# A change to a kernel

A Trainium2 kernel in Tile. Each change is traced through the code before it is run; then its result is given, and at the end why.

## The inputs

From the reference program:

~~~python
kernel_name = 'mk_conv_preact_d2_conv_nhwc256_1cafa3'
def setup_inputs(seed: int = 0):
    np.random.seed(seed)
    _w = jnp.asarray
    def _rec_inputs():
        import jax
        import jax.numpy as jnp
        _gk = jax.random.key(seed)
        x = -0.0003929 + 0.9999 * jax.random.normal(jax.random.fold_in(_gk, 1), (16, 64, 64, 256), jnp.float32)
        return x
    x = _rec_inputs()
    def _L0_conv_setup():
        import jax, jax.numpy as jnp
        import numpy as np
        HEADS = 8
        DIM_HEAD = 32
        SCALE = DIM_HEAD ** (-0.5)
        key = jax.random.key(seed)
        k1, k2, k3 = jax.random.split(key, 3)
        B, H, W, C = (16, 64, 64, 256)
        hidden = HEADS * DIM_HEAD
        x = jax.random.normal(k1, (B, H, W, C), dtype=jnp.float32)
        w_qkv = jax.random.normal(k2, (C, 3 * hidden), dtype=jnp.float32) * (1.0 / np.sqrt(C))
        w_out = jax.random.normal(k3, (hidden, C), dtype=jnp.float32) * (1.0 / np.sqrt(hidden))
        return {'x': x, 'w_qkv': w_qkv, 'w_out': w_out}
    _L0_conv_all = _L0_conv_setup()
    _L0_conv_in = {k: v for k, v in _L0_conv_all.items() if k in ('w_qkv', 'w_out', )}
    del _L0_conv_all
    def _L1_conv_setup():
        import jax, jax.numpy as jnp
        import numpy as np
        KSZ = 7
        HEADS, HS = (8, 32)
        F = HEADS * HS
        def _unfold(x, k):
            p = (k - 1) // 2
            B, H, W, C = x.shape
            xp = jnp.pad(x, ((0, 0), (p, p), (p, p), (0, 0)))
            pats = [xp[:, i:i + H, j:j + W, :] for i in range(k) for j in range(k)]
            return jnp.stack(pats, axis=-1)
        key = jax.random.key(seed)
        ks = jax.random.split(key, 8)
        B, H, W, C = (2, 64, 64, 256)
        s = 1.0 / np.sqrt(C).astype(np.float32)
        return {'x': jax.random.normal(ks[0], (B, H, W, C), jnp.float32), 'Wq': jax.random.normal(ks[1], (C, F), jnp.float32) * s, 'bq': jnp.zeros((F,), jnp.float32), 'Wk': jax.random.normal(ks[2], (C, F), jnp.float32) * s, 'bk': jnp.zeros((F,), jnp.float32), 'Wv': jax.random.normal(ks[3], (C, F), jnp.float32) * s, 'bv': jnp.zeros((F,), jnp.float32), 'emb0': jax.random.normal(ks[4], (F // 2, KSZ, 1), jnp.float32), 'emb1': jax.random.normal(ks[5], (F // 2, 1, KSZ), jnp.float32)}
    _L1_conv_all = _L1_conv_setup()
    _L1_conv_in = {k: v for k, v in _L1_conv_all.items() if k in ('Wq', 'bq', 'Wk', 'bk', 'Wv', 'bv', 'emb0', 'emb1', )}
    del _L1_conv_all
    return {
        "x": x,
        "L0_conv_w_qkv": _L0_conv_in["w_qkv"],
        "L0_conv_w_out": _L0_conv_in["w_out"],
        "L1_conv_Wq": _L1_conv_in["Wq"],
        "L1_conv_bq": _L1_conv_in["bq"],
        "L1_conv_Wk": _L1_conv_in["Wk"],
        "L1_conv_bk": _L1_conv_in["bk"],
        "L1_conv_Wv": _L1_conv_in["Wv"],
        "L1_conv_bv": _L1_conv_in["bv"],
        "L1_conv_emb0": _L1_conv_in["emb0"],
        "L1_conv_emb1": _L1_conv_in["emb1"],
    }
~~~

## The kernel

This version passes the check below. Parts that the changes do not touch are left out, as marked.

~~~python
from contextlib import ExitStack
import numpy as np
import concourse.bass as bass
import concourse.tile as tile
from concourse import mybir
from concourse._compat import with_exitstack
from concourse.masks import make_identity
F32 = mybir.dt.float32
BF16 = mybir.dt.bfloat16
I32 = mybir.dt.int32
AF = mybir.ActivationFunctionType
ALU = mybir.AluOpType
AX = mybir.AxisListType
PSUM = bass.MemoryType.PSUM
DRAM = bass.MemoryType.DRAM
P = 128
W = 64
C = 256
HEADS, HD = 8, 32
NS = 8
NT = W * W
KS, PAD = 7, 3
WP = 72
NB = WP // 8
WIN = 8 + 2 * PAD
NCH = WIN // 2 * WIN
RING = 16
SLOTS = 2 * RING + KS - 1
BIG = 1e30
SCALE = HD**-0.5
ORDERED = {mybir.EngineType.PE, mybir.EngineType.Activation, mybir.EngineType.DVE, mybir.EngineType.SP}
# ... lines 32 to 41 stand in the diff
C_COLS = 768
def shape_constants():
    p = np.arange(P)
    c = np.zeros((P, C_COLS), np.float32)
    c[:, C_GRP : C_GRP + P] = (p[:, None] // 8 == p[None, :] // 8) / 8.0
    slot = p % 64
    r = np.arange(RING)
    off = (slot[:, None] - r[None, :]) % RING
    for hg in range(2):
        dyn = (slot >= 32 + 16 * hg) & (slot < 48 + 16 * hg)
        sel = (off[:, :, None] == np.arange(KS)) & dyn[:, None, None]
        c[:, C_DSEL + 112 * hg : C_DSEL + 112 * (hg + 1)] = sel.reshape(P, -1)
        c[:, C_RING + 16 * hg : C_RING + 16 * (hg + 1)] = np.where(dyn[:, None] & (off >= KS), -BIG, 0)
        stat = (slot >= 32) & ~dyn
        far = (slot[:, None] - np.arange(W)[None, :]) % RING >= KS
        c[:, C_STAT + 64 * hg : C_STAT + 64 * (hg + 1)] = np.where(stat[:, None] & far, -BIG, 0)
    for pl in range(2):
        head = 2 * pl + p // 64
        c[:, C_HSEL + 128 * pl : C_HSEL + 128 * (pl + 1)] = p[:, None] // HD == head[None, :]
    rr, cc = np.divmod(np.arange(WP * WP), WP)
# ... lines 62 to 70 stand in the diff
        self.tc, self.nc, self.cp, self.io = tc, nc, cp, io
        cpk = io["cpk"]
        def tile_of(shape, name):
            return cp.tile(shape, F32, tag=name, name=name)
        self.ident = ident = tile_of([P, P], "ident")
        make_identity(nc, ident)
        self.grp = tile_of([P, P], "grp")
        nc.sync.dma_start(self.grp, cpk[:, C_GRP : C_GRP + P])
        self.wqkv_sb = tile_of([P, 2, 3 * C], "wqkv")
        self.wout_sb = tile_of([P, 2, C], "wout")
        for dst, src in ((self.wqkv_sb, "w_qkv"), (self.wout_sb, "w_out")):
            nc.sync.dma_start(dst, io[src].rearrange("(k p) f -> p k f", p=P))
        self.bk_sb = tile_of([P, 2], "bk")
        nc.sync.dma_start(self.bk_sb, io["bk"].rearrange("(k p) -> p k", p=P), allow_slow_non_contiguous=True)
        self.bv_sb = tile_of([P, C], "bv")
        nc.sync.dma_start(self.bv_sb, io["bv"].partition_broadcast(P))
        self.ctx_bd = [tile_of([P, P], f"ctxbd{i}") for i in range(2)]
        self.blockdiag = tile_of([P, P], "blockdiag")
        nc.gpsimd.memset(self.blockdiag, 0.0)
        for h in range(4):
# ... lines 91 to 111 stand in the diff
                    nc.vector.tensor_copy(emb_bd[rows, hg, :KS, h], emb_sb[rows, hg])
                emb = emb_bd[:, hg].rearrange("p a b -> p (a b)")
                pt = psum(f"wqT{hg}")
                for k in range(2):
                    nc.tensor.transpose(pt[:, k * P : (k + 1) * P], wq_sb[:, k, hg * P : (hg + 1) * P], self.ident)
                nc.vector.tensor_copy(wqT[:, hg], pt[:, :C])
                for k in range(2):
                    pe = psum(f"we{hg}{k}")
                    nc.tensor.matmul(pe[:, :32], wqT[:, hg, k * P : (k + 1) * P], emb, start=True, stop=True)
                    nc.vector.tensor_copy(self.wpos[:, k, 32 * hg : 32 * hg + 32], pe[:, :32])
                pb = psum(f"be{hg}")
                nc.tensor.matmul(pb[:32, :1], emb, self.biases[:, 2 + hg : 3 + hg], start=True, stop=True)
                for a in range(2):
                    p0 = 64 * a + 32 * hg
                    nc.vector.tensor_copy(self.biases[p0 : p0 + 32, 4:5], pb[:32, :1])
    def residues(self, psum):
        tc, nc, cp, io, ident = self.tc, self.nc, self.cp, self.io, self.ident
        cpk = io["cpk"]
        def tile_of(shape, name):
            return cp.tile(shape, F32, tag=name, name=name)
        self.wk_sb = tile_of([P, 2, C], "wk")
        self.wv_sb = tile_of([P, 2, C], "wv")
        for dst, src in ((self.wk_sb, "wk"), (self.wv_sb, "wv")):
# ... lines 135 to 141 left out
        with tc.tile_pool(name="setup", bufs=1) as sp:
            wq_sb = sp.tile([P, 2, C], F32, tag="wq", name="wq_sb")
# ... lines 144 to 150 left out
            emb_sb = sp.tile([P, 2, KS], F32, tag="emb", name="emb_sb")
            nc.sync.dma_start(emb_sb[:, 0], io["emb0"].rearrange("p a b -> p (a b)"))
            nc.sync.dma_start(emb_sb[:, 1], io["emb1"].rearrange("p a b -> p (a b)"))
            emb_bd = sp.tile([P, 2, 4, KS], F32, tag="embbd", name="emb_bd")
# ... lines 155 to 157 left out
            wqT = sp.tile([P, 2, C], F32, tag="wqT", name="wqT")
# ... lines 159 to 194 left out
                    be = sp.tile([P, KS], F32, tag="be", name=f"be{hg}{pl}_sb")
# ... lines 196 to 215 left out
        for _ in self.group_steps(stats, eps, small, psum, name, result):
# ... lines 217 to 229 left out
        mean = small.tile([P, 2], F32, tag="gnm", name=f"gnm{name}")
# ... lines 231 to 240 left out
        rstd = small.tile([P, 2], F32, tag="gnr", name=f"gnr{name}")
# ... lines 242 to 256 left out
        for hg in range(2):
# ... lines 258 to 265 left out
        for hg in range(2):
# ... lines 267 to 275 left out
        for hg in range(2):
            nc.vector.tensor_tensor(self.ctx_bd[hg], pxs[hg][:, :P], self.blockdiag, ALU.mult)
        for hg in range(2):
# ... lines 279 to 296 left out
    def values(self, s, xn, pv, v4):
        nc = self.nc
        pv = pv.rearrange("p a (t c) -> p (a t) c", c=C)
        for t in range(4):
            n0 = s * 512 + t * P
            for k in range(2):
                nc.tensor.matmul(pv[:, t], xn[:, k, n0 : n0 + P], self.wv_sb[:, k], start=(k == 0), stop=(k == 1))
        v4 = v4.rearrange("p (t c) -> p t c", c=C)
        nc.vector.tensor_tensor(v4, pv, self.bv_sb.unsqueeze(1).to_broadcast([P, 4, C]), ALU.add)
        return v4
def attention_fast(tc, io, ok):
    nc = tc.nc
    with ExitStack() as ctx:
        cp = ctx.enter_context(tc.tile_pool(name="cp", bufs=1))
        ps = ctx.enter_context(tc.tile_pool(name="ps", bufs=1, space=PSUM))
        double = [ps.tile([P, 2, 512], F32, tag=f"pd{i}", name=f"pd{i}") for i in range(2)]
        single = [ps.tile([P, 512], F32, tag=f"ps{i}", name=f"ps{i}") for i in range(4)]
        turn = [0, 0]
        def psum2():
            turn[0] += 1
            return double[turn[0] % 2]
# ... lines 318 to 358 stand in the diff
        wk = w2
        bias = cp.tile([P, 5], F32, tag="bias", name="bias")
        bv = cp.tile([P, C], F32, tag="bvn", name="bvn")
        ones = cp.tile([P, HD], F32, tag="ones", name="ones")
        nc.gpsimd.memset(ones, 1.0)
        zb = cp.tile([P, P], BF16, tag="zb", name="zb")
        nc.gpsimd.memset(zb, 0.0)
        tops = cp.tile([P, 32], F32, tag="tops", name="tops")
        others = cp.tile([P, 32], F32, tag="others", name="others")
        nc.gpsimd.memset(tops, 0.0)
        nc.gpsimd.memset(others, 0.0)
        work = ctx.enter_context(tc.tile_pool(name="work", bufs=4))
        tail = ctx.enter_context(tc.tile_pool(name="tail", bufs=1))
        sums = ctx.enter_context(tc.tile_pool(name="sums", bufs=3))
        vwin = ctx.enter_context(tc.tile_pool(name="vwin", bufs=2))
        small = ctx.enter_context(tc.tile_pool(name="small", bufs=2))
        def work_tile(name):
            return work.tile([P, 1024], F32, tag="work", name=name)
        def window(name):
            return vwin.tile([P, 2 * NB * P], F32, tag="vw", name=name)
        def watch(total, x, w):
            nc.gpsimd.tensor_tensor(total[:, :w], total[:, :w], x, ALU.add)
        def strip(s):
            return slice(s * 512, (s + 1) * 512)
        def halves(b):
            return [img[0][0], img[1][b % 2]], [img[0][1], img[1][1 - b % 2]]
        def load_half(b, k):
            x = halves(b)[0][k]
            for s in ORDER:
                nc.sync.dma_start(x[:, strip(s)], xc[b, :, k, strip(s)])
        def load_tokens(b, q):
            t = window(f"xtok{b}_{q}")[:, : 8 * (C + 1)].rearrange("p (t c) -> p t c", c=C + 1)
# ... lines 391 to 393 left out
        def strip_stats(st, x, k, s):
            nc.vector.bn_stats(st[:, k, s], x[k][:, strip(s)])
        def stats_tile(name):
            return small.tile([P, 2, NS, 6], F32, tag="st", bufs=1, name=name)
        def normalise(xn, x, mean, rstd, s):
# ... lines 399 to 415 stand in the diff
            def first(p):
                return ORDER[p // 2] * 512 + (p % 2) * 2 * P
            def queries_keys(p):
                ps = psum2()
                for t in range(2):
                    n0 = first(p) + t * P
                    for k in range(2):
                        nc.tensor.matmul(
                            ps[:, t], xn[k][:, n0 : n0 + P], n.wqkv_sb[:, k, : 2 * C], start=(k == 0), stop=(k == 1)
                        )
                e = work_tile(f"eq{b}_{p}").rearrange("p (t c) -> p t c", t=2)
# ... lines 427 to 446 left out
            def transposed(p):
# ... lines 448 to 453 left out
                dst = qq[:, :, first(p) : first(p) + 2 * P]
                src = pt.rearrange("p (g c) -> p g c", g=2)
                if p % 2:
                    nc.scalar.copy(dst, src)
                else:
                    nc.vector.tensor_copy(dst, src)
            for p in range(16 + 1):
                if p < 16:
# ... lines 462 to 467 stand in the diff
                    context(p - 1)
                    if p % 4 == 0 and p // 4 + 1 < 4:
                        xtok[p // 4 + 1] = load_tokens(b, p // 4 + 1)
                if p >= 2:
                    transposed(p - 2)
            r = small.tile([P, 2, 1], F32, tag="krz", name=f"krz{b}")
            z = small.tile([P, 2, 1], F32, tag="kz", name=f"kz{b}")
            cc = work_tile(f"cc{b}")[:, : 2 * C].rearrange("p (a c) -> p a c", c=C)
            for hg in range(2):
                nc.vector.reciprocal(r[:, hg], pc[hg][:, C : C + 1])
                nc.vector.scalar_tensor_tensor(cc[:, hg], pc[hg][:, :C], r[:, hg], mu, ALU.mult, ALU.subtract)
            transposed(15)
            cT = work_tile(f"cT{b}")[:, :512].rearrange("p (a c) -> p a c", c=P)
            n.output_weights(cc, rstd, bank, cT, w2, f"{b}")
            for hg in range(2):
                nc.vector.tensor_copy(z[:, hg], pc[hg][:, C : C + 1])
            watch(tops, r.rearrange("p a b -> p (a b)"), 2)
            watch(others, z.rearrange("p a b -> p (a b)"), 2)
# ... lines 486 to 505 stand in the diff
        def scale(to, w, rstd):
            for k in range(2):
                nc.vector.tensor_scalar(to[:, k], w[:, k], rstd[:, k : k + 1], None, ALU.mult)
        def fold_bias(mean, weights, columns, psum):
            for i in columns:
                for a in range(2):
                    half = slice(64 * a, 64 * a + 64)
                    for k in range(2):
                        w = weights[:, k] if i == 4 else weights[:, k, P * (i % 2) + 64 * a : P * (i % 2) + 64 * a + 64]
                        nc.tensor.matmul(psum[half, i : i + 1], w, mean[:, k : k + 1], start=(k == 0), stop=(k == 1))
            span = slice(columns[0], columns[-1] + 1)
            nc.vector.tensor_tensor(bias[:, span], n.biases[:, span], psum[:, span], ALU.subtract)
        def evacuate(i, dst, src, bias):
            if i:
                nc.scalar.activation(dst, src, AF.Identity, bias=bias)
            else:
                nc.vector.tensor_scalar(dst, src, bias, None, ALU.add)
        def placed(a, hg):
            return a.rearrange("p (r w) -> p r w", w=W) if hg == 0 else a.rearrange("p (w r) -> p r w", r=W)
        def positional_products(i, x, pair):
            for k in range(2):
                for a in range(2):
                    nc.tensor.matmul(
                        single[i][64 * a : 64 * a + 64],
                        wpos[:, k],
                        x[k][:, strip(pair[a])],
                        start=(k == 0),
                        stop=(k == 1),
                    )
        def positional(i, pair):
            for a in range(2):
                for hg in range(2):
                    rows = slice(64 * a + 32 * hg, 64 * a + 32 * hg + 32)
# ... lines 539 to 553 stand in the diff
                p0 = 64 * (h % 2) + 32
                row = pos[hg][0, RING, h]
                src = bass.AP(row.tensor, row.offset, [[4 * W, RING], [SLOTS * 4 * W, W], [1, W]])
                nc.sync.dma_start(qq[p0 + RING * hg : p0 + RING * hg + RING, h // 2], src)
                nc.sync.dma_start(qq[p0 + RING * (1 - hg) : p0 + RING * (1 - hg) + RING, h // 2], io["ring"])
        def values(b, s, x):
            pv, _ = banks()
            v4 = work_tile(f"v4_{b}_{s}").rearrange("p (t c) -> p t c", c=C)
            for i in range(2):
                pi = pv[i].rearrange("p (t c) -> p t c", c=C)
                for t in range(2):
                    n0 = s * 512 + (2 * i + t) * P
                    for k in range(2):
                        nc.tensor.matmul(pi[:, t], x[k][:, n0 : n0 + P], wv[:, k], start=(k == 0), stop=(k == 1))
            for i in range(2):
# ... lines 569 to 588 stand in the diff
                    for a in range(2):
                        for k in range(2):
                            nc.tensor.matmul(
                                ps[a],
                                wgt[:, k, hg * P : (hg + 1) * P],
                                x[k][:, strip(pair[a])],
                                start=(k == 0),
                                stop=(k == 1),
                            )
                    for a in range(2):
                        for h in range(4):
                            rows = slice(h * HD, (h + 1) * HD)
                            d0 = 64 * (h % 2)
                            for u, p0, m, w, view in pieces(pair[a]):
                                src = view(ps[a][rows])
                                if what:
# ... lines 605 to 621 stand in the diff
            def by_row(a):
                return a.rearrange("p (r w) -> p r w", w=16) if hg == 0 else a.rearrange("p (w r) -> p r w", r=16)
            def moved(a):
                return a if hg == 0 else a.rearrange("p r w -> p w r")
            def rows_of(a, r0, r1):
                if hg == 0:
                    return a.rearrange("p (h n) -> p h n", h=4)[:, :, 16 * r0 : 16 * r1]
                return a.rearrange("p (x r) -> p x r", r=16)[:, :, r0:r1]
            def scores(t, c):
                ps = psum2()
                lo, hi = span(c)
                r0, r1 = lo - 8 * c + 2 * PAD, hi - 8 * c + 2 * PAD
                for pl in range(2):
                    for e, u, w0, w1 in ((0, 2 * t, 0, 10), (1, 2 * t + 1, 0, 16), (0, 2 * t + 2, 10, 16)):
                        for ab in range(2):
                            rows = slice(64 * ab, 64 * ab + 64)
# ... lines 638 to 669 left out
            def weighted(t, c, e, z, vw):
# ... lines 671 to 692 left out
                for i in range(2):
                    a, m = max(lo, 32 * i), min(hi, 32 * i + 32)
                    for h in range(4 if a < m else 0):
# ... lines 696 to 698 left out
                        else:
                            src = z[:, x0, 16 * (a - lo) : 16 * (m - lo)]
# ... lines 701 to 707 left out
            def finish(t):
# ... lines 709 to 718 left out
                watch(others, rc[:, 0], 32)
                watch(tops, rc[:, 1], 32)
                rz = r.rearrange("p (r j w) -> p j r w", j=2, w=8)
                pv = pv.rearrange("p j (r w) -> p j r w", w=8) if hg == 0 else pv.rearrange("p j (w r) -> p j r w", w=8)
                for j in range(2):
                    nc.vector.tensor_tensor(pv[:, j], pv[:, j], rz[:, j], ALU.mult)
                    add = pv[:, j]
                    w0 = 16 * t + 8 * j
                    for s in (2 * t + j, (2 * t + j + 1) % NS):
                        for _, p0, m, w, view in pieces(s):
# ... lines 729 to 735 stand in the diff
                new = None
                if step < len(groups):
                    i, g = groups[step]
                    new = (i, g, [])
                    for c in range(2 * g, min(2 * g + 2, NB)):
# ... lines 741 to 746 stand in the diff
                    i, g, es = held
                    for c, e, z in es:
                        weighted(UNITS[i], c, e, z, vw[i])
                    if g == 4:
                        vw.pop(i)
                        if i + 2 < 4:
                            vw[i + 2] = load_window(b, hg, UNITS[i + 2])
# ... lines 754 to 783 stand in the diff
                pairs = [ORDER[i : i + 2] for i in range(0, NS, 2)]
                positional_products(0, x, pairs[0])
                pb = bank("fold")
                fold_bias(mean, wpos, (4,), pb)
                scale(wv, wv, rstd)
# ... lines 789 to 792 left out
                pv = bank("foldv")
# ... lines 794 to 799 left out
                for i, s in enumerate(KEYED):
                    values(b, s, x)
                    if i == 1:
                        scale(wk, wk, rstd)
                        scale(wq, wq, rstd)
                    if i == 3:
                        load_rings(0)
                pb = bank("fold2")
                fold_bias(mean, wk, (0, 1), pb)
# ... lines 809 to 818 stand in the diff
                    for s in ((3,), (4, 5), (6, 7), (1, 2, 0))[i]:
                        nc.sync.dma_start(out[b, :, hg, strip(s)], y[hg][:, strip(s)])
                def between0(i, g):
                    if more and i == 0 and g == 0:
                        load_weights(wv, "wv")
                    if g == 4:
# ... lines 825 to 838 stand in the diff
                    if g == 4:
                        if more and i >= 2:
                            xtok[i - 2] = load_tokens(b + 1, i - 2)
# ... lines 842 to 847 stand in the diff
                    if i == 2 and g == 0:
                        steps = n.group_steps(st, 1e-5, small, next_bank, f"0_{b + 1}", gn)
                    if i == 2 and g < 3:
# ... lines 851 to 857 stand in the diff
                nc.vector.tensor_reduce(m[:, i : i + 1], total, AX.X, ALU.add)
            nc.vector.tensor_reduce(m[:, 3:4], m[:, :3], AX.X, ALU.add)
            pm = bank("range_t")
            nc.tensor.transpose(pm[:1, :P], m[:, 3:4], n.ident)
            worst = small.tile([1, 1], F32, tag="worst", name="worst")
            nc.vector.tensor_reduce(worst, pm[:1, :P], AX.X, ALU.add)
            nc.vector.tensor_scalar(ok, worst, 1e30, None, ALU.is_le)
def attention_general(tc, io):
    nc = tc.nc
    with ExitStack() as ctx:
        cp = ctx.enter_context(tc.tile_pool(name="gcp", bufs=1))
# ... lines 869 to 879 left out
        kaug = [cp.tile([P, WP, WP], F32, tag=f"kaug{i}", name=f"kaug{i}") for i in range(2)]
# ... lines 881 to 884 left out
        xc, xt, out, v = io["xc"], io["xt"], io["out"], io["vimg"]
        with tc.tile_pool(name="gzeros", bufs=1) as zp:
            zero = zp.tile([WP, WP * C // 4], F32, tag="zero", name="gzero")
# ... lines 888 to 890 left out
        B = xc.shape[0]
        x = cp.tile([P, 2, NT], F32, tag="gx", name="gx")
        xn = cp.tile([P, 2, NT], F32, tag="gxn", name="gxn")
        qk = cp.tile([P, 2, NT], F32, tag="gqk", name="gqk")
        w2 = cp.tile([P, 2, C], F32, tag="gw2", name="gw2")
        work = ctx.enter_context(tc.tile_pool(name="gwork", bufs=4))
        win = ctx.enter_context(tc.tile_pool(name="gwin", bufs=1))
        tok = ctx.enter_context(tc.tile_pool(name="gtok", bufs=1))
        small = ctx.enter_context(tc.tile_pool(name="gsmall", bufs=2))
        def work_tile(name):
            return work.tile([P, 1024], F32, tag="work", name=name)
        def strip(s):
            return slice(s * 512, (s + 1) * 512)
        def group_norm(eps, name):
            st = small.tile([P, 2, NS, 6], F32, tag="st", name=f"gst{name}")
# ... lines 906 to 908 left out
            mean, rstd = n.group_stats(st, eps, small, psum_o, f"g{name}")
# ... lines 910 to 913 left out
        def regroup(back):
            for k in range(2):
                t = xn[:, k]
                flat, strips = (x[:, k], t) if back else (t, x[:, k])
                flat = flat.rearrange("p (r m d) -> p r m d", m=RING, d=4)
                for u in range(NB):
                    if 0 < u < NB - 1:
                        part = strips[:, strip(u)].rearrange("p (r w) -> p r w", w=8)
                        w0 = 8 * u - PAD
                        spans = [(w0, 8)] if u % 2 else [(w0, PAD), (w0 + PAD, 8 - PAD)]
                        for w, m in spans:
                            a = flat[:, :, w % RING : w % RING + m, w // RING]
# ... lines 926 to 935 stand in the diff
            for s in range(NS):
                nc.sync.dma_start(x[:, :, strip(s)], src[:, :, strip(s)])
            mean, rstd = group_norm(1e-5, "0")
            mu = n.spread(mean, psum_o, small, "g")
            rz = []
            for hg in range(2):
                kt = qk[:, hg]
                km = small.tile([P, NS], F32, tag="km", name=f"gkm{hg}")
                for s in range(NS):
                    pk = psum1(f"gpk{hg}_{s}")
# ... lines 946 to 958 left out
                for q in range(4):
                    sl = kt[:, q * 1024 : (q + 1) * 1024]
# ... lines 961 to 968 left out
                xtok = tok.tile([P, 4, C], F32, tag="xtok", name=f"gxtok{s}")
# ... lines 970 to 1040 left out
        def local_attention(hg):
# ... lines 1042 to 1090 left out
            for s in range(NS):
                vw = win.tile([NCH, 2, 8, P], F32, tag="vw", name=f"gvw{hg}_{s}")
# ... lines 1093 to 1098 left out
                for t in range(4):
# ... lines 1100 to 1131 left out
                    for c in range(2):
                        pt = psum1(f"gpt{hg}_{s}_{t}_{c}")
                        for h in range(4):
                            n0 = h * 2 * NCH + c * NCH
# ... lines 1136 to 1147 left out
                xv = x[:, hg, strip(s)].rearrange("p (r m8 w d) -> p m8 d r w", m8=2, w=8, d=4)
                ov = o.rearrange("p (d m8 r w) -> p m8 d r w", m8=2, r=8, w=8)
                for m8 in range(2):
                    nc.vector.tensor_tensor(xv[:, m8], ov[:, m8], xv[:, m8], ALU.add)
        for b in range(B):
            image(xc[b], xt[b], out[b])
@with_exitstack
# ... lines 1155 to 1161 stand in the diff
    ok = flags.tile([1, 1], I32, tag="ok", name="ok")
    attention_fast(tc, io, ok)
    rv = nc.values_load(ok[0:1, 0:1], min_val=0, max_val=1)
    with tc.If(rv < 1):
        attention_general(tc, io)
_WEIGHTS = {
    "w_qkv": "L0_conv_w_qkv",
    "w_out": "L0_conv_w_out",
    "wq": "L1_conv_Wq",
# ... lines 1171 to 1178 left out
def kernel(**inputs):
# ... lines 1180 to 1182 left out
    x = np.asarray(inputs["x"])
    B = x.shape[0]
    order = block_order()
    rows = x.reshape(B, NT, C)[:, order]
    tiles = rows.reshape(B, NS, 4, P, C)[:, list(ORDER)].reshape(B, NS // 2, 8, P, C)
    arrays = {
        "xc": np.ascontiguousarray(rows.transpose(0, 2, 1).reshape(B, 2, P, NT).transpose(0, 2, 1, 3)),
        "xt": np.ascontiguousarray(tiles.transpose(0, 1, 3, 2, 4)),
# ... lines 1191 to 1197 stand in the diff
    }
    io["out"] = nc.dram_tensor("out_0", (B, P, 2, NT), F32, kind="ExternalOutput").ap()
    with tile.TileContext(nc) as tc:
        attention_kernel(tc, io)
    r = run_bass_kernel_spmd(nc, [{f"in_{n}": a for n, a in arrays.items()}], core_ids=[0])
    y = np.empty((B, NT, C), np.float32)
    y[:, order] = np.asarray(r.results[0]["out_0"]).transpose(0, 3, 2, 1).reshape(B, NT, C)
    return y.reshape(B, W, W, C)
~~~

## The check

Each version is built for the chip and then run in the instruction-level simulator with its race detector on. The run must end, and the outputs must be finite and agree with the reference within bounds. A version can fail by a data race, a semaphore race, a deadlock, NaN or inf, wrong values, a read of memory that it has not written, or a refusal by the build. The simulator fills memory that was never written with NaN and refuses most reads of bytes that still belong to an earlier tile. Tile gives a tile its slot at its first write; tiles of one tag take their slots in the order in which the code first writes them, while other ready work may be reordered; a deadlock over slots is found when the kernel is built.

## Change 1, to the kernel above

~~~diff
--- before.py
+++ after.py
@@ -32,10 +32,10 @@
 UNITS = (1, 2, 3, 0)
 KEYED = (2, 3, 4, 5, 6, 7, 1, 0)
 ORDER = (3, 4, 5, 6, 7, 1, 2, 0)
-EDGE = (5, 3)
+EDGE = 3
 def block_order():
     pos = np.arange(NT).reshape(W, W)
-    edge = [pos[16 * g : 16 * g + 16, a:e].ravel() for g in range(4) for a, e in ((0, EDGE[0]), (W - EDGE[1], W))]
+    edge = [np.concatenate([pos[:, W - EDGE :], pos[:, : 8 - EDGE]], 1).ravel()]
     inner = [pos[:, 8 * u - PAD : 8 * u - PAD + 8].ravel() for u in range(1, NB - 1)]
     return np.concatenate(edge + inner)
 C_GRP, C_DSEL, C_RING, C_STAT, C_HSEL = 0, 128, 352, 384, 512
@@ -62,9 +62,11 @@
     o = np.arange(RING)[:, None]
     onehot = np.concatenate([rr[None] % RING == o, cc[None] % RING == o]).astype(np.float32)
     blocks = onehot.reshape(2 * RING, WP, NB, 8).transpose(0, 2, 1, 3).reshape(2 * RING, -1)
+    left = p % 8 >= EDGE
+    edge = np.stack([left, ~left], 1).astype(np.float32)
     far = np.where((np.arange(RING)[:, None] - np.arange(W)[None]) % RING >= KS, -BIG, 0.0)
     ring = np.broadcast_to(far[:, None, :], (RING, W, W)).reshape(RING, NT)
-    return c, onehot, np.ascontiguousarray(blocks), ring.astype(np.float32)
+    return c, onehot, np.ascontiguousarray(blocks), ring.astype(np.float32), edge
 class Net:
     def __init__(self, tc, cp, io):
         nc = tc.nc
@@ -91,21 +93,22 @@
             nc.gpsimd.memset(self.blockdiag[HD * h : HD * (h + 1), HD * h : HD * (h + 1)], 1.0)
         self.neghalf = tile_of([P, 1], "neghalf")
         nc.gpsimd.memset(self.neghalf, -0.5)
-    def positions(self, psum):
+    def positions(self, psum, work_tile):
         tc, nc, cp, io = self.tc, self.nc, self.cp, self.io
         self.wpos = cp.tile([P, 2, 2 * 32], F32, tag="wpos", name="wpos")
         self.biases = cp.tile([P, 5], F32, tag="biases", name="biases")
         nc.sync.dma_start(self.biases[:, 0:2], io["bk"].rearrange("(k p) -> p k", p=P), allow_slow_non_contiguous=True)
         nc.sync.dma_start(self.biases[:, 2:4], io["bq"].rearrange("(k p) -> p k", p=P), allow_slow_non_contiguous=True)
-        with tc.tile_pool(name="setup", bufs=1) as sp:
-            wq_sb = sp.tile([P, 2, C], F32, tag="wq", name="wq_sb")
-            nc.sync.dma_start(wq_sb, io["wq"].rearrange("(k p) f -> p k f", p=P))
-            emb_sb = sp.tile([P, 2, KS], F32, tag="emb", name="emb_sb")
-            nc.sync.dma_start(emb_sb[:, 0], io["emb0"].rearrange("p a b -> p (a b)"))
-            nc.sync.dma_start(emb_sb[:, 1], io["emb1"].rearrange("p a b -> p (a b)"))
-            emb_bd = sp.tile([P, 2, 8, 4], F32, tag="embbd", name="emb_bd")
-            nc.gpsimd.memset(emb_bd, 0.0)
-            wqT = sp.tile([P, 2, C], F32, tag="wqT", name="wqT")
+        both = work_tile("wq_both").rearrange("p (a k c) -> p a k c", a=2, k=2)
+        wq_sb, wqT = both[:, 0], both[:, 1]
+        nc.sync.dma_start(wq_sb, io["wq"].rearrange("(k p) f -> p k f", p=P))
+        emb = work_tile("emb_both")
+        emb_sb = emb[:, : 2 * KS].rearrange("p (g o) -> p g o", g=2)
+        nc.sync.dma_start(emb_sb[:, 0], io["emb0"].rearrange("p a b -> p (a b)"))
+        nc.sync.dma_start(emb_sb[:, 1], io["emb1"].rearrange("p a b -> p (a b)"))
+        emb_bd = emb[:, 64:128].rearrange("p (g o h) -> p g o h", g=2, o=8)
+        nc.gpsimd.memset(emb_bd, 0.0)
+        if True:
             for hg in range(2):
                 for h in range(4):
                     rows = slice(32 * h, 32 * h + 32)
@@ -318,41 +321,29 @@
         def banks():
             i = turn[1] % 4
             turn[1] += 1
-            if i % 2:
-                return single[i - 1 : i + 1], (0, 1)
-            return [double[i // 2][:, j] for j in range(2)], (i // 2, i // 2)
+            if i >= 2:
+                return single[2 * i - 4 : 2 * i - 2], (0, 1)
+            return [double[i][:, j] for j in range(2)], (i, i)
         def bank(name):
             return psum2()[:, 0]
         def next_bank(name):
             return double[(turn[0] + 1) % 2][:, 0]
-        n = Net(tc, cp, io)
-        n.positions(bank)
         xc, xt, out, vpad, pos = io["xc"], io["xt"], io["out"], io["vpad"], io["pos"]
         B = xc.shape[0]
-        with tc.tile_pool(name="zeros", bufs=1) as zp:
-            zero = zp.tile([P, 8 * C], F32, tag="zero", name="zero")
-            nc.gpsimd.memset(zero, 0.0)
-            last = WP - PAD - W
-            for v in vpad:
-                rows = v.rearrange("a r w c -> a r (w c)")
-                for r0, m in ((0, PAD), (WP - last, last)):
-                    for a in range(NB):
-                        nc.sync.dma_start(rows[a, r0 : r0 + m], zero[:m])
-                nc.sync.dma_start(v[0, PAD : PAD + W, :PAD].rearrange("r w c -> r (w c)"), zero[:W, : PAD * C])
-                nc.sync.dma_start(v[NB - 1, PAD : PAD + W, PAD:].rearrange("r w c -> r (w c)"), zero[:W, : last * C])
-            far = zp.tile([W, 8 * C], F32, tag="far", name="far")
-            nc.gpsimd.memset(far, -BIG)
-            for d in pos:
-                for i in range(2):
-                    part = d[:, RING + 8 * i : RING + 8 * i + 8].rearrange("a s h w -> a (s h w)")
-                    nc.sync.dma_start(part, far)
         img = [[cp.tile([P, NT], F32, tag=f"img{k}{i}", name=f"img{k}{i}") for i in range(2)] for k in range(2)]
+        for j in range(4):
+            for k in range(2):
+                for t in ORDER[2 * j : 2 * j + 2]:
+                    sl = slice(t * 512, (t + 1) * 512)
+                    nc.sync.dma_start(img[k][0][:, sl], xc[0, :, k, sl])
+        n = Net(tc, cp, io)
         qq = cp.tile([P, 2, NT], F32, tag="qq", name="qq")
         kaug = [cp.tile([P, NB, WP, 8], F32, tag=f"kaug{i}", name=f"kaug{i}") for i in range(2)]
         for k in kaug:
             for ab in range(2):
                 nc.gpsimd.memset(k[64 * ab : 64 * ab + 32], 0.0)
-                nc.sync.dma_start(k[64 * ab + 32 : 64 * ab + 64].rearrange("p a b c -> p (a b c)"), io["blocks"])
+        edge = cp.tile([P, 2], F32, tag="edge", name="edge")
+        nc.sync.dma_start(edge, io["edge"])
         w2 = cp.tile([P, 2, C], F32, tag="w2", name="w2")
         wpos = cp.tile([P, 2, 64], F32, tag="wposn", name="wposn")
         wq, wv = (cp.tile([P, 2, C], F32, tag=f"w{i}n", name=f"w{i}n") for i in "qv")
@@ -399,17 +390,23 @@
             for k in range(2):
                 n.normalise(xn[k][:, strip(s)], x[k][:, strip(s)], mean, rstd, k)
         def pieces(s):
-            if s:
-                yield s, 0, 8, 8 * s - PAD, lambda a: a.rearrange("p (r w) -> p r w", w=8)
-                return
-            for u, p0, m, n0, w in ((0, PAD, EDGE[0], 0, 0), (NB - 1, 0, EDGE[1], 16 * EDGE[0], W - EDGE[1])):
-                def view(a, m=m, n0=n0):
-                    part = a.rearrange("p (g n) -> p g n", g=4)[:, :, n0 : n0 + 16 * m]
-                    return part.rearrange("p g (r w) -> p g r w", w=m)
-                yield u, p0, m, w, view
-        def by_rows(a, like):
-            return a.rearrange("p (g r) w -> p g r w", g=4) if len(like.shape) == 4 else a
-        def layer0(b, x, xn, mean, rstd, xtok, ready):
+            cut = [(s, 0, 8, 8 * s - PAD)] if s else [(NB - 1, 0, EDGE, W - EDGE), (0, EDGE, 8 - EDGE, 0)]
+            for u, p0, m, w in cut:
+                yield u, p0, m, w, lambda a, p0=p0, m=m: a.rearrange("p (r w) -> p r w", w=8)[:, :, p0 : p0 + m]
+        def fill():
+            for d in pos:
+                part = d[:, RING : 2 * RING].rearrange("a s h w -> a (s h w)")
+                nc.sync.dma_start(part, qq[:W, 0])
+            for k in kaug:
+                for ab in range(2):
+                    nc.sync.dma_start(k[64 * ab + 32 : 64 * ab + 64].rearrange("p a b c -> p (a b c)"), io["blocks"])
+            zero = kaug[0][:32].rearrange("p a b c -> p (a b c)")
+            for v in vpad:
+                flat = v.rearrange("u h n c d -> (u h n) (c d)").rearrange("(a x) y -> a x y", a=8)
+                for a in range(8):
+                    row = flat[a]
+                    nc.sync.dma_start(bass.AP(row.tensor, row.offset, [[NB * WP * 8, 32], [1, NB * WP * 8]]), zero)
+        def layer0(b, x, xn, mean, rstd, xtok, ready, midway=None):
             mu = None
             pc, other = single[:2], single[2:]
             eq = {}
@@ -462,6 +459,8 @@
                     if p % 2 == 0 and p // 2 + 1 < NS and p // 2 + 1 >= ready:
                         normalise(xn, x, mean, rstd, ORDER[p // 2 + 1])
                     eq[p] = queries_keys(p)
+                if p == 8 and midway:
+                    midway()
                 if p == 1:
                     mu = n.spread(mean, lambda name: other[1], small, f"{b}")
                 if 1 <= p <= 16:
@@ -486,20 +485,19 @@
             st = stats_tile(f"st1_{b}")
             for s in ORDER:
                 py, _ = banks()
-                for hg in range(2):
-                    for co in range(2):
-                        nc.tensor.matmul(
-                            py[co],
-                            w2[:, hg, co * P : (co + 1) * P],
-                            qq[:, hg, strip(s)],
-                            start=(hg == 0),
-                            stop=(hg == 1),
-                        )
+                for i in range(4):
+                    hg, co = divmod(i, 2) if s == ORDER[0] else (i % 2, i // 2)
+                    nc.tensor.matmul(
+                        py[co],
+                        w2[:, hg, co * P : (co + 1) * P],
+                        qq[:, hg, strip(s)],
+                        start=(hg == 0),
+                        stop=(hg == 1),
+                    )
                 for co in range(2):
                     xv = x[co][:, strip(s)]
                     nc.vector.tensor_tensor(xv, py[co], xv, ALU.add)
-                for k in range(2):
-                    strip_stats(st, x, k, s)
+                    strip_stats(st, x, co, s)
             return st
         def load_weights(to, name):
             nc.sync.dma_start(to, io[name].rearrange("(k p) f -> p k f", p=P))
@@ -539,15 +537,15 @@
                     image = placed(qq[32 * hg : 32 * hg + 32, 0], hg)
                     for _, _, m, w, view in pieces(pair[a]):
                         src = view(single[i][rows])
-                        evacuate(i % 2, by_rows(image[:, :, w : w + m], src), src, bias[rows, 4:5])
+                        evacuate(i % 2, image[:, :, w : w + m], src, bias[rows, 4:5])
         def store_rings():
             line = SLOTS * 4 * W
             for hg in range(2):
                 for a in range(4):
-                    for o in (0, RING):
-                        row = pos[hg][RING * a, o]
-                        dst = bass.AP(row.tensor, row.offset, [[W, 4 * KS], [line + 4 * W, RING], [1, W]])
-                        src = qq[32 * hg : 32 * hg + 4 * KS, 0, 1024 * a : 1024 * (a + 1)]
+                    for o, r in ((RING, 0), (0, RING - KS + 1)):
+                        row = pos[hg][RING * a + r, o + r]
+                        dst = bass.AP(row.tensor, row.offset, [[W, 4 * KS], [line + 4 * W, RING - r], [1, W]])
+                        src = qq[32 * hg : 32 * hg + 4 * KS, 0, W * (RING * a + r) : W * RING * (a + 1)]
                         nc.sync.dma_start(dst, src)
         def load_rings(hg):
             for h in range(4):
@@ -569,20 +567,25 @@
                 pi = pv[i].rearrange("p (t c) -> p t c", c=C)
                 nc.vector.tensor_tensor(v4[:, 2 * i : 2 * i + 2], pi, bv.unsqueeze(1).to_broadcast([P, 2, C]), ALU.add)
             v = vpad[b % 2]
-            line = 8 * C
-            if s:
-                row = v[s, PAD, 0]
-                nc.sync.dma_start(bass.AP(row.tensor, row.offset, [[C, P], [RING * line, 4], [1, C]]), v4)
-                return
-            for u, w, m, p0 in ((0, PAD, EDGE[0], 0), (NB - 1, 0, EDGE[1], 16 * EDGE[0])):
-                for t in range(4):
-                    row = v[u, PAD + 16 * t, w]
-                    nc.sync.dma_start(
-                        bass.AP(row.tensor, row.offset, [[line, 16], [C, m], [1, C]]), v4[p0 : p0 + 16 * m, t]
-                    )
+            cuts = ((0, 64 - 8 * PAD, 8 * PAD, 0), (64 - 8 * PAD, P - 8 * PAD, 0, 1), (P - 8 * PAD, P, 0, 2))
+            parts = [(s, v4)]
+            if s == 0:
+                parts = []
+                for i, u in enumerate((0, NB - 1)):
+                    one = work_tile(f"v4_{b}_{s}_{u}").rearrange("p (t c) -> p t c", c=C)
+                    nc.vector.tensor_scalar(one, v4, edge[:, i : i + 1], None, ALU.mult)
+                    parts.append((u, one))
+            for u, vt in parts:
+                for hg, queue in enumerate((nc.sync, nc.scalar)):
+                    for p0, p1, n0, c in cuts:
+                        row = v[u, hg, n0, c]
+                        place = bass.AP(row.tensor, row.offset, [[NB * P, p1 - p0], [2 * P, 4], [1, P]])
+                        queue.dma_start(place, vt[p0:p1, :, hg * P : (hg + 1) * P])
         def keys_queries(b, hg, x):
             for what in range(2):
                 for i in range(0, NS, 2):
+                    if what and i == NS - 2:
+                        yield
                     ps, engines = banks()
                     pair = KEYED[i : i + 2]
                     wgt = wq if what else wk
@@ -605,17 +608,17 @@
                                     dst = placed(qq[d0 : d0 + HD, h // 2], hg)[:, :, w : w + m]
                                 else:
                                     dst = kaug[h // 2][d0 : d0 + HD, u, PAD : PAD + W, p0 : p0 + m]
-                                evacuate(engines[a], by_rows(dst, src), src, bias[rows, 2 * what + hg : 2 * what + hg + 1])
+                                if what and hg:
+                                    dst, src = dst.rearrange("p r w -> p w r"), src.rearrange("p r w -> p w r")
+                                evacuate(engines[a], dst, src, bias[rows, 2 * what + hg : 2 * what + hg + 1])
         def load_window(b, hg, t):
             vw = window(f"vw{b}_{hg}_{t}").rearrange("p (j c d) -> p j c d", j=2, d=P)
             v = vpad[b % 2]
             for j in range(2):
                 for e, u in enumerate((2 * t + 2 * j, 2 * t + 1)):
-                    row = v[u, 0, 0, hg * P : (hg + 1) * P]
-                    src = bass.AP(row.tensor, row.offset, [[C, 64], [64 * C, NB], [1, P]])
-                    nc.sync.dma_start(vw[64 * e : 64 * e + 64, j], src)
+                    nc.sync.dma_start(vw[64 * e : 64 * e + 64, j], v[u, hg])
             return vw
-        def local_attention(b, hg, x, y, vw, after_scores, between):
+        def local_attention(b, hg, x, y, vw, queries, after_scores, between):
             outs, zs = single[:2], single[2:]
             def span(c):
                 return max(8 * c - 2 * PAD, 0), min(8 * c + 8, W)
@@ -729,7 +732,7 @@
                             a, e = max(w, w0), min(w + m, w0 + 8)
                             if a < e:
                                 xv, yv = (view(i[hg][:, strip(s)])[..., a - w : e - w] for i in (x, y))
-                                nc.gpsimd.tensor_tensor(yv, xv, by_rows(add[:, :, a - w0 : e - w0], xv), ALU.add)
+                                nc.gpsimd.tensor_tensor(yv, xv, add[:, :, a - w0 : e - w0], ALU.add)
             groups = [(i, g) for i in range(4) for g in range(5)]
             held = None
             for step in range(len(groups) + 1):
@@ -741,6 +744,8 @@
                         e = scores(UNITS[i], c)
                         new[2].append((c, e, both_chunks(UNITS[i], c, e, before) if c else None))
                         before = e
+                    if step == 0:
+                        next(queries, None)
                     if step == len(groups) - 1:
                         after_scores()
                 if held:
@@ -754,30 +759,32 @@
                         finish(UNITS[i])
                     between(i, g)
                 held = new
-        load_weights(wv, "wv")
-        wm = small.tile([P, 2], F32, tag="wm", name="wm")
-        nc.vector.tensor_reduce(wm[:, 0:1], wv.rearrange("p a b -> p (a b)"), AX.X, ALU.max, apply_absolute_value=True)
-        nc.vector.tensor_reduce(wm[:, 1:2], n.bv_sb, AX.X, ALU.max, apply_absolute_value=True)
-        nc.vector.tensor_scalar(wm, wm, 1e27, None, ALU.mult)
-        watch(others, wm, 2)
+        nc.gpsimd.memset(qq[:W, 0], -BIG)
         with tc.manual_schedule(engines=ORDERED):
             x, xn = halves(0)
             st = stats_tile("st0_0")
-            for k in range(2):
-                load_half(0, k)
-            for k in range(2):
-                for s in ORDER:
-                    strip_stats(st, x, k, s)
+            for j in range(4):
+                for k in range(2):
+                    for s in ORDER[2 * j : 2 * j + 2]:
+                        strip_stats(st, x, k, s)
             gn = n.group_stats(st, 1e-5, small, bank, "0_0")
             xtok = {q: load_tokens(0, q) for q in range(2)}
             for s in ORDER[:2]:
                 normalise(xn, x, *gn, s)
             load_weights(wv, "wv")
             load_weights(wq, "wq")
+            fill()
+            def midway():
+                n.positions(bank, work_tile)
+                wm = small.tile([P, 2], F32, tag="wm", name="wm")
+                nc.vector.tensor_reduce(wm[:, 0:1], wv.rearrange("p a b -> p (a b)"), AX.X, ALU.max, apply_absolute_value=True)
+                nc.vector.tensor_reduce(wm[:, 1:2], n.bv_sb, AX.X, ALU.max, apply_absolute_value=True)
+                nc.vector.tensor_scalar(wm, wm, 1e27, None, ALU.mult)
+                watch(others, wm, 2)
             for b in range(B):
                 more = b + 1 < B
                 x, xn = halves(b)
-                st = layer0(b, x, xn, *gn, xtok, 2)
+                st = layer0(b, x, xn, *gn, xtok, 2, None if b else midway)
                 load_weights(wk, "wk")
                 mean, rstd = n.group_stats(st, 1e-5, small, bank, f"1_{b}")
                 scale(wpos, n.wpos, rstd)
@@ -809,10 +816,10 @@
                 fold_bias(mean, wq, (2, 3), pb)
                 vw = {i: load_window(b, 0, UNITS[i]) for i in range(2)}
                 if more:
-                    load_half(b + 1, 1)
                     st = stats_tile(f"st0_{b + 1}")
                     x_next, xn_next = halves(b + 1)
-                keys_queries(b, 0, x)
+                queries = keys_queries(b, 0, x)
+                next(queries)
                 y = [xn[0], x[1]]
                 vw1 = {}
                 def store_out(hg, i):
@@ -825,14 +832,15 @@
                         if i >= 2:
                             vw1[i - 2] = load_window(b, 1, UNITS[i - 2])
                         store_out(0, i)
-                    if more and i and g < 3 and 3 * (i - 1) + g < NS:
-                        strip_stats(st, x_next, 1, ORDER[3 * (i - 1) + g])
-                local_attention(b, 0, x, y, vw, lambda: load_rings(1), between0)
-                keys_queries(b, 1, x)
-                if more:
-                    load_weights(wq, "wq")
-                if more:
-                    load_half(b + 1, 0)
+                    if more and g < 4:
+                        s = ORDER[4 * (i % 2) + g]
+                        if i < 2:
+                            nc.sync.dma_start(x_next[1][:, strip(s)], xc[b + 1, :, 1, strip(s)])
+                        else:
+                            strip_stats(st, x_next, 1, s)
+                local_attention(b, 0, x, y, vw, queries, lambda: load_rings(1), between0)
+                queries = keys_queries(b, 1, x)
+                next(queries)
                 steps, gn, xtok = None, [], {}
                 def between1(i, g):
                     nonlocal steps
@@ -842,6 +850,9 @@
                         store_out(1, i)
                     if not more:
                         return
+                    if i == 0 and g == 0:
+                        load_weights(wq, "wq")
+                        load_half(b + 1, 0)
                     if i == 1 and g < 4:
                         for s in ORDER[2 * g : 2 * g + 2]:
                             strip_stats(st, x_next, 0, s)
@@ -851,7 +862,7 @@
                         next(steps, None)
                     if i == 3 and g in (1, 2):
                         normalise(xn_next, x_next, *gn, ORDER[g - 1])
-                local_attention(b, 1, x, y, vw1, lambda: None, between1)
+                local_attention(b, 1, x, y, vw1, queries, lambda: None, between1)
             m = small.tile([P, 4], F32, tag="range", name="range")
             nc.gpsimd.memset(m, 0.0)
             for i, total in enumerate((tops, others)):
@@ -926,10 +937,9 @@
                             c = part[:, :, w - w0 : w - w0 + m]
                             nc.vector.tensor_copy(c if back else a, a if back else c)
                     else:
-                        m, n0, w = (EDGE[0], 0, 0) if u == 0 else (EDGE[1], 16 * EDGE[0], W - EDGE[1])
-                        part = strips[:, strip(0)].rearrange("p (g n) -> p g n", g=4)[:, :, n0 : n0 + 16 * m]
-                        c = part.rearrange("p g (r w) -> p g r w", w=m)
-                        a = flat.rearrange("p (g r) m d -> p g r m d", g=4)[:, :, :, w % RING : w % RING + m, w // RING]
+                        j0, m, w = (EDGE, 8 - EDGE, 0) if u == 0 else (0, EDGE, W - EDGE)
+                        c = strips[:, strip(0)].rearrange("p (r w) -> p r w", w=8)[:, :, j0 : j0 + m]
+                        a = flat[:, :, w % RING : w % RING + m, w // RING]
                         nc.vector.tensor_copy(c if back else a, a if back else c)
                 nc.vector.tensor_copy(x[:, k], t)
         def image(src, tokens, dst):
@@ -1155,7 +1165,7 @@
 def attention_kernel(ctx: ExitStack, tc: tile.TileContext, io):
     nc = tc.nc
     dram = ctx.enter_context(tc.tile_pool(name="dram", bufs=1, space=DRAM))
-    io["vpad"] = [dram.tile([NB, WP, 8, C], F32, tag=f"vpad{i}", name=f"vpad{i}") for i in range(2)]
+    io["vpad"] = [dram.tile([NB, 2, 64, NB, P], F32, tag=f"vpad{i}", name=f"vpad{i}") for i in range(2)]
     io["pos"] = [dram.tile([W, SLOTS, 4, W], F32, tag=f"pos{i}", name=f"pos{i}") for i in range(2)]
     io["vimg"] = dram.tile([WP, WP, C], F32, tag="vimg", name="vimg")
     flags = ctx.enter_context(tc.tile_pool(name="flags", bufs=1))
@@ -1191,7 +1201,7 @@
     }
     for name, given in _WEIGHTS.items():
         arrays[name] = np.ascontiguousarray(inputs[given])
-    arrays["cpk"], arrays["onehot"], arrays["blocks"], arrays["ring"] = shape_constants()
+    arrays["cpk"], arrays["onehot"], arrays["blocks"], arrays["ring"], arrays["edge"] = shape_constants()
     io = {
         n: nc.dram_tensor(f"in_{n}", a.shape, mybir.dt.from_np(a.dtype), kind="ExternalInput").ap()
         for n, a in arrays.items()
~~~

### Trace

1. Hunks in order.
 - `EDGE = 3`, `block_order`, `pieces`, `regroup`: strip 0 becomes 64 rows of [columns 61..63, 0..4].
 - `shape_constants`, `edge` tile: a new [128, 2] mask.
 - `positions`: its `setup` pool goes; two `work` tiles replace it.
 - `banks`: double, double, single, single rotation.
 - Zero pool removed; `fill` writes `pos` from `qq` and `vpad` from `kaug`.
 - `layer0`: `midway` at p == 8; output loop reordered.
 - `store_rings`: ring offsets. `values`, `load_window`, `vpad`: new shape [9, 2, 64, 9, 128].
 - `keys_queries` becomes a generator; loads move into `between0` and `between1`.
 - `wm` and `positions` move under `manual_schedule`.

2. Strip 0. `np.concatenate([pos[:, 61:], pos[:, :5]], 1)` gives 8 columns per row. `pieces(0)` yields (8, 0, 3, 61) and (0, 3, 5, 0), viewing columns 0..2 and 3..7. `regroup` uses (3, 5, 0) for u == 0 and (0, 3, 61) otherwise. The total is 512 + 7*512 = 4096. The orders agree.

3. The mask. `left = p % 8 >= 3` goes to u = 0 and `~left` to u = 8. A token is 128t + p, so p % 8 is its column in the strip. Window 0 holds image columns 0..4 in places 3..7, window 8 holds 61..63 in places 0..2, and the other places must be zero. The product with 0 supplies this. `edge` is loaded by `nc.sync.dma_start(edge, io["edge"])` and `arrays["edge"]` exists under that name.

4. The new `vpad` addressing. The old token index in a window is 8*(3 + row) + w = 24 + 128t + p, with chunk = index // 64. For p = 0..39, n = 24..63 and c = 2t. For p = 40..103, n = 0..63 and c = 2t + 1. For p = 104..127, n = 0..23 and c = 2t + 2, at most 8. The three `cuts` say (0, 40, 24, 0), (40, 104, 0, 1), (104, 128, 0, 2), and the step `[2 * P, 4]` moves two chunks. `load_window` reads `v[u, hg]`, [64, 9, 128], into an equal shape.

5. Does `fill` cover the padding? Each `flat[a]` has 144 * 1152 = 165888 elements and 32 * 5184 = 165888; eight of these make 1327104 = 9*2*64*9*128. The source is `kaug[0][:32]`, memset to 0.0, and keys enter it only later in program order. Nothing is left unwritten.

6. The rings. `part` has 16*4*64 = 4096 elements per row, as does `qq[:W, 0]`, which `nc.gpsimd.memset(qq[:W, 0], -BIG)` writes. `load_rings` reads slots 16..31. With o = 16, r = 0 the rows write slots 16 + r to 22 + r. With o = 0 only r >= 10 can reach slot 16, since r + 6 >= 16; the new start is 16 - 7 + 1 = 10. The omitted copies land in slots below 16, which nobody reads. The source starts at W * (16a + r), matching the count 16 - r.

7. `banks`: i = 0, 1 give `double[0]`, `double[1]`; i = 2 gives `single[0:2]`, i = 3 gives `single[2:4]`. All are legal slices. In the output loop the first strip runs hg 0 for both co and then hg 1; later strips run co 0 for both hg and then co 1. Each co lies in its own bank, so one start flag does not clear another group: the Trainium skill's PSUM page limits that clear to the bank and quadrants written.

8. The generator. The first `next(queries)` runs all keys and query pairs i = 0, 2, 4, stopping at `what and i == NS - 2`. The second, at step 0, runs strips 1 and 0 after the scores of c = 0 and 1. `UNITS[0]` is 1, so the first scores name windows 2, 3, 4, already evacuated. The `wq` reload is in `between1(0, 0)`, after that second `next`. This order holds.

9. Slots of tag `work`. The pool is `bufs=4` and each `work_tile` takes one slot. Before the change `positions` took none. Now it takes `wq_both` and `emb_both`. How many others are alive when `midway` runs?
 - p = 0: eq0 is written.
 - p = 1: eq1 is written, then `context(0)`.
 - p = 2: eq2, `context(1)`, `transposed(0)`. At the first write of eq2, eq0 to eq2 are held.
 - p = 7: eq7, `context(6)`, `transposed(5)`, after which eq5 is free.
 - p = 8: `eq[p] = queries_keys(p)` writes eq8, and then `midway()` runs, before `context(7)` and `transposed(6)`.
 Held at that point are eq6, eq7 and eq8: three.

10. Does `transposed` still need eq6? Lines 448 to 453 are left out. What is printed is that queries and keys of two token tiles (`: 2 * C`, t = 2) go into the one `work` tile kept in `eq[p]`, and that `transposed(p)` puts 2*P tokens of queries into `qq` one trip after `context(p)`. The queries must survive until then, and the printed lines give no other store for them. So eq6 is held across `midway`.

11. Inside `midway`, `wq_both` gets its first write from the `wq` DMA and takes the fourth slot. `emb_both` gets its first from `nc.sync.dma_start(emb_sb[:, 0], ...)` and needs a fifth. Can `wq_both` free its slot? No: `wqT` is its second half, and the `we` matmul reads `wqT` together with `emb`. Can eq6 free its slot? Only after the PE work of `transposed(6)`.

12. Can that PE work move ahead? The loop is inside `tc.manual_schedule(engines=ORDERED)`, and `ORDERED` names PE, Activation, DVE and SP. `transposed(6)` is written after every matmul of `positions`, and those matmuls read `emb_bd`, a view of `emb_both`. The chain is: `emb_both` waits for eq6; eq6 waits for `transposed(6)` on PE; PE stands at the `we` matmul, which waits for `emb_both`. eq7 and eq8 are freed later still. The cycle closes for b = 0 on every schedule that keeps the written engine order.

13. Other new `work` use: `values` at s = 0 holds v4 plus two masked tiles, three in all, and earlier ones are freed by DMAs already issued. `cc` and `cT` follow the p loop with only eq15 still pending. Neither exceeds four.

14. Weighing. The layouts, the fill, the rings and the generator come out right by count. The `work` tag comes out at five live tiles against four slots at p == 8, with the release behind the waiter on an ordered engine. That is met while the kernel is being built, before any value is computed. What stays uncertain is the left-out body of `transposed`; should it not read `eq`, the rest points to a pass. The forecast is a deadlock over slots.

Verdict before the run: it deadlocks (chance of passing: 14 in 100).

### Result

The version deadlocked.

~~~text
DeadlockException: Deadlock detected!
Tile xtok0_3_469 (needed by I-470, InstMemset from kernel.py::382) is waiting for a slot of tag 'vw' of pool 'vwin' (bufs=2); all of that tag's slots are held by xtok0_1_201, xtok0_2_331.
Tile emb_both_428 (needed by I-431, InstMemset from kernel.py::110) is waiting for a slot of tag 'work' of pool 'work' (bufs=4); all of that tag's slots are held by eq0_6_367, eq0_7_389, eq0_8_413, wq_both_426.
If the tiles on a line above must be live at the same time, raise bufs= for their tag or give some of them another tag.
  line 1210, in kernel: with tile.TileContext(nc) as tc:
~~~

## Trying a fix

Steps 9 to 12 found this: `emb_both_428` (I-431) needs a fifth `work` slot beside `eq0_6_367`, `eq0_7_389`, `eq0_8_413` and `wq_both_426`. The `vw` line follows: `xtok0_3_469` waits for `xtok0_1_201`, last needed by `context(7)`, written after `midway()`. Calling `midway()` before `queries_keys(8)` leaves two slots.

~~~diff
--- before.py
+++ after.py
@@ -459,7 +459,7 @@
                     if p % 2 == 0 and p // 2 + 1 < NS and p // 2 + 1 >= ready:
                         normalise(xn, x, mean, rstd, ORDER[p // 2 + 1])
+                    if p == 8 and midway:
+                        midway()
                     eq[p] = queries_keys(p)
-                if p == 8 and midway:
-                    midway()
                 if p == 1:
                     mu = n.spread(mean, lambda name: other[1], small, f"{b}")
~~~

At the moved call only eq6 and eq7 are live, since `transposed(5)` is already written. `wq_both` and `emb_both` make four, and `eq8` waits only for work written before it. `context(7)` can then free `xtok0_1`. The banks are persistent tiles whose reuse is ordered, and no new space is taken. The remaining risk is a second fault, in the new `vpad` layout, `fill` or the generator. Chance of passing: 85 in 100.

The patched version passed the check.

The run confirms that the build and the simulated check pass, though the patched version was not run on a chip. The patch cures the fault for the check and keeps all of change 1; it gives up issuing `queries_keys(8)` ahead of `positions`. "last needed by `context(7)`" is a guess at left-out lines. No run tested `fill`, `vpad` or the generator alone.

## Why change 1 failed

A tile waits while all slots of its tag are held; the message applies that rule, and a deadlock over slots is found when the kernel is built. `tc.manual_schedule(engines=ORDERED)` keeps the written order on PE and DVE, so `transposed(6)`, written behind the matmuls of `positions` that need `emb_both`, cannot free `eq6` first. Before change 1, `positions` drew from its own `setup` pool and ran ahead of the loop.

On a chip. The build stops while the instructions are being ordered, so no program exists and nothing reaches a chip.

The trace in hindsight. Steps 9 to 12 decided it. Step 11 takes the first write of `emb_both` from `nc.sync.dma_start(emb_sb[:, 0], ...)`, the first in written order; the waiter in the message is an InstMemset, which is `nc.gpsimd.memset(emb_bd, 0.0)`, and Pool is not in `ORDERED`. The cycle is unchanged. Step 10 rested on the left-out body of `transposed`; the result settles that eq6 is still held. The trace did not follow tag `vw`, whose two slots were also held. The patched version keeps the layouts, fill and rings of steps 2 to 6.

To carry over. When setup work is moved into a pipelined loop and borrows tiles of the loop's own tag, count the tiles live at the call and add the borrowed ones. If the sum exceeds `bufs`, the slots that are short must be freed by work that, on an ordered engine, is not written behind work that needs the borrowed tiles.
